# A change to a kernel

A Trainium2 kernel in raw Bass. Each change is traced through the code before it is run; then its result is given, and at the end why.

## The inputs

From the reference program:

~~~python
kernel_name = 'mk_conv_preact_d2_conv_nchw64_r2_cadf5b'
~~~

The reference program's inputs, by name, type and shape:

~~~text
x: float32 [8, 32, 128, 128]
L0_conv_depthwise_weights: float32 [32, 1, 3, 3]
L0_conv_pointwise_weights: float32 [32, 32, 1, 1]
L0_conv_attention_weights: float32 [32, 32]
L0_conv_global_attention_weight: float32 [32, 32]
L1_conv_w_off: float32 [64, 32, 3, 3]
L1_conv_w_conv: float32 [32, 32, 3, 3]
L1_conv_b_conv: float32 [32]
~~~

## The kernel

This version passes the check below. Parts that the changes do not touch are left out, as marked.

~~~python
import concourse.bass as bass
from concourse import mybir
from contextlib import ExitStack
def deformable_preact_kernel(nc, x, dw_w, pw_w, att_w, glob_w, off_w, conv_w, conv_b, out):
    fp32 = mybir.dt.float32
    int32 = mybir.dt.int32
    ALU = mybir.AluOpType
    ACT = mybir.ActivationFunctionType
    AX = mybir.AxisListType.X
    NB, C, H, W = x.shape
    Q = C
    P = 4 * Q
    BL = H // 4
    WP = W + 2
    HQ, WQ = H // 2, W // 2
    WQP = WQ + 2
    KR = 8
    NK = HQ // KR
    NG = BL // 4
    CH = KR * WQ
    TAPS = 9
    EPS = 1e-5
    DMA = 16
    LOADS, COPIES, QUADS = 4, 2, 16
    A_MOVES, B_MOVES = 16, 4
    STORES = [5, 4]
    NEXT_CONV1 = [[0, 1], [2, 3], [4], [5], [6], [7], [], []]
    LAST_CONV2 = [[], [], [0], [1], [2], [3], [4, 5], [6, 7]]
    END_CONV2 = [[], [], [0, 1], [2, 3], [4, 5], [6, 7], [], []]
    NEXT_STATS = [[], [0, 1], [2, 3], [4], [5], [6, 7], [], []]
    LAST_ADDS = LAST_CONV2
    END_ADDS = END_CONV2
    X1_NORM = 6
    CONV2_SETUP = 0
    CONV2_BIAS = 1
    ctx = ExitStack()
    with ctx:
        def sb(name, shape, dt=fp32):
            return ctx.enter_context(nc.sbuf_tensor(name, shape, dt))
        def pb(name, shape):
            return ctx.enter_context(nc.psum_tensor(name, shape, fp32))
        def sem(name):
            return ctx.enter_context(nc.semaphore(name))
        xa = sb("xa", [P, BL, WP])
        xb = sb("xb", [P, BL + 1, WP])
        mapa = sb("mapa", [P, BL, WP])
        mapb = sb("mapb", [P, BL + 1, WP])
        x1a = [sb(f"x1a{n}", [P, BL + 1, WP]) for n in range(3)]
# ... lines 49 to 54 left out
        mapped = sb("mapped", [P, HQ, WQ])
# ... lines 56 to 60 left out
        w2 = sb("w2", [P, 3, 2 * C])
# ... lines 62 to 109 left out
        c2_ps = [pb(f"c2_ps{n}", [P, 4 * W]) for n in range(2)]
# ... lines 111 to 113 left out
        s_setup = {e: sem(f"setup_{e}") for e in ("pool", "dve", "act", "pe")}
        cleared = sem("pads_cleared")
        xa_loaded = [sem(f"xa_loaded{n}") for n in range(2)]
        xb_copied = [sem(f"xb_copied{n}") for n in range(2)]
        x1b_copied = [sem(f"x1b_copied{n}") for n in range(2)]
        quad_x1 = [sem(f"x1_quads_loaded{n}") for n in range(2)]
        mapa_moved = [sem(f"mapa_moved{n}") for n in range(4)]
        mapb_moved = [sem(f"mapb_moved{n}") for n in range(4)]
        stored = [sem(f"stored{n}") for n in range(2)]
        x_pads = sem("x_pads")
        x1_pads = sem("x1_pads")
        map_pads = sem("map_pads")
        x_mean = sem("x_mean")
        x1_mean = sem("x1_mean")
# ... lines 128 to 136 left out
        conv1_done = sem("conv1_done")
        x1_ready = sem("x1_ready")
        off_done = sem("off_done")
# ... lines 140 to 144 left out
        mapped_ready = sem("mapped_ready")
        conv2_done = sem("conv2_done")
        out_ready = sem("out_ready")
# ... lines 148 to 158 left out
        pool_step = sem("pool_step")
        GENERAL_STEPS = 200
        NS = H // 32
        def by_pairs(rows, r0, c0):
            a = rows[:, r0:r0 + 1, c0:c0 + WQ]
            step = list(rows[:, 0:2, 0:1].ap[1])[0]
            return bass.AP(tensor=a.tensor, offset=a.offset,
                           ap=[list(a.ap[0]), [step, 2], [2 * step, KR // 2], [1, WQ]])
        def every_other_3(rows, r0):
            a = rows[:, r0:r0 + 1, 0:WQ]
            step = list(rows[:, 0:2, 0:1].ap[1])[0]
            return bass.AP(tensor=a.tensor, offset=a.offset,
                           ap=[list(a.ap[0]), [1, 3], [2 * step, KR // 2], [1, WQ]])
        def split(tile):
            return tile.rearrange("p (n j) w -> p n j w", n=2)
        block = ctx.enter_context(nc.Block())
        @block.sync
        def _(sp):
# ... lines 177 to 181 left out
            HB = BL // 2
            def wait_apart(sem_, value):
                if not (isinstance(value, int) and value <= 0):
                    sp.wait_ge(sem_, value)
                    sp.sem_inc(sp_step, 1)
            def load_xa(i, half):
                rows = x[i].rearrange("c (b r) w -> c b r w", r=4)
                b = slice(half * HB, half * HB + HB)
                for q in range(4):
                    sp.dma_start(xa[Q * q:Q * q + Q, b, 1:W + 1], rows[:, b, q, :]).then_inc(xa_loaded[half], DMA)
            def copy_xb(half):
                b, e = half * HB, half * HB + HB
                sp.dma_start(xb[0:2 * Q, b + 1:e + 1, :], xa[2 * Q:P, b:e, :]).then_inc(xb_copied[half], DMA)
                sp.dma_start(xb[2 * Q:P, b:e, :], xa[0:2 * Q, b:e, :]).then_inc(xb_copied[half], DMA)
            def copy_x1b(par, half):
                b, e = half * HB, half * HB + HB
                sp.dma_start(x1b[0:2 * Q, b:e, :], x1a[par][2 * Q:P, b:e, :]).then_inc(x1b_copied[half], DMA)
                sp.dma_start(x1b[2 * Q:P, b:e, :], x1a[par][0:2 * Q, b + 1:e + 1, :]).then_inc(x1b_copied[half], DMA)
            def move_quads(par, half):
                for wh in range(2):
                    for hh in range(2):
                        p = Q * (2 * wh + hh)
                        c0, c1, d0 = (0, WQ + 1, 1) if wh == 0 else (WQ - 1, W, 0)
                        for q in range(4):
                            lo, hi = (0, 8) if half == 0 else (8, 17 if q < 2 else 16)
                            if hh == 0 and q == 0:
                                lo = max(lo, 1)
                            if hh == 1 and q == 1:
                                hi = min(hi, 16)
                            sp.dma_start(x1_quads[p:p + Q, 4 * lo + q:4 * (hi - 1) + q + 1:4, d0:d0 + c1 - c0],
                                         x1a[par][Q * q:Q * q + Q, HQ // 4 * hh + lo:HQ // 4 * hh + hi,
                                                  1 + c0:1 + c1]).then_inc(quad_x1[half], DMA)
            def move_mapa(dc):
                for wh in range(2):
                    for hh in range(2):
                        p = Q * (2 * wh + hh)
                        b = HQ // 4 * hh + 4 * dc
                        for q in range(4):
                            sp.dma_start(mapa[Q * q:Q * q + Q, b:b + 4, 1 + WQ * wh:1 + WQ * wh + WQ],
                                         mapped[p:p + Q, 16 * dc + q:16 * dc + q + 13:4, :])\
                              .then_inc(mapa_moved[dc], DMA)
            def move_mapb(i, dc):
                wait_apart(mapa_moved[dc], A_MOVES * DMA * (i + 1))
                for hh in range(2):
                    b = HQ // 4 * hh + 4 * dc
                    sp.dma_start(mapb[0:2 * Q, b + 1:b + 5, :], mapa[2 * Q:P, b:b + 4, :])\
                      .then_inc(mapb_moved[dc], DMA)
                    sp.dma_start(mapb[2 * Q:P, b:b + 4, :], mapa[0:2 * Q, b:b + 4, :])\
                      .then_inc(mapb_moved[dc], DMA)
            def store(i, par, part):
                image = out[i].rearrange("c (b r) w -> c b r w", r=4)
                b, e = part * HB, part * HB + HB
                for q in range(1, 4):
                    sp.dma_start(image[:, b:e, q - 1, :], x1a[par][Q * q:Q * q + Q, b:e, 1:W + 1])\
                      .then_inc(stored[part], DMA)
                b0, e0 = (1, HB) if part == 0 else (HB, BL)
                sp.dma_start(image[:, b0 - 1:e0 - 1, 3, :], x1a[par][0:Q, b0:e0, 1:W + 1]).then_inc(stored[part], DMA)
                if part == 0:
                    sp.dma_start(image[:, BL - 1:BL, 3, :], x1a[par][0:Q, BL:BL + 1, 1:W + 1])\
                      .then_inc(stored[part], DMA)
            sp.dma_start(w_off_sb, off_w.rearrange("o c a b -> o (c a b)")).then_inc(l1_load, DMA)
            sp.dma_start(w_conv_sb, conv_w.rearrange("o c a b -> o (c a b)")).then_inc(l1_load, DMA)
# ... lines 244 to 249 left out
            for half in range(2):
                sp.wait_ge(xa_loaded[half], LOADS * DMA)
                copy_xb(half)
            sp.wait_ge(conv1_done, 5)
            load_xa(1, 0)
            sp.wait_ge(x1_ready, 5)
            copy_x1b(0, 0)
            sp.wait_ge(conv1_done, 8)
            load_xa(1, 1)
            sp.wait_ge(x1_ready, 8)
            copy_x1b(0, 1)
            move_quads(0, 0)
            move_quads(0, 1)
            for half in range(2):
                sp.wait_ge(xa_loaded[half], 2 * LOADS * DMA)
                copy_xb(half)
            for i in range(NB):
                prev, nxt, after = i >= 1, i + 1 < NB, i + 2 < NB
                if prev:
                    sp.wait_ge(off_done, NK * i)
                    copy_x1b(i % 3, 1)
                    sp.wait_ge(map_pads, i)
                    for dc in range(3):
                        sp.wait_ge(mapped_ready, NK * (i - 1) + 2 * dc + 2)
                        move_mapa(dc)
                    for dc in range(2):
                        move_mapb(i - 1, dc)
                    sp.wait_ge(mapped_ready, NK * i)
                    move_mapa(3)
                    move_quads(i % 3, 1)
                    for dc in range(2, 4):
                        move_mapb(i - 1, dc)
                if after:
                    sp.wait_ge(conv1_done, 8 * (i + 1) + 5)
                    load_xa(i + 2, 0)
                if nxt:
                    sp.wait_ge(x1_ready, 8 * (i + 1) + 5)
                    sp.wait_ge(off_done, NK * i + 4)
                    copy_x1b((i + 1) % 3, 0)
                if after:
                    sp.wait_ge(xa_loaded[0], LOADS * DMA * (i + 3))
                    copy_xb(0)
                if prev and not nxt:
                    sp.wait_ge(out_ready, 8 * (i - 1) + 4)
                    store(i - 1, (i - 1) % 3, 0)
                if after:
                    sp.wait_ge(conv1_done, 8 * (i + 1) + 8)
                    load_xa(i + 2, 1)
                if nxt:
                    sp.wait_ge(x1_ready, 8 * (i + 1) + 8)
                    sp.wait_ge(mapped_ready, NK * i + 4)
                    move_quads((i + 1) % 3, 0)
                if prev and nxt:
                    sp.wait_ge(out_ready, 8 * (i - 1) + 4)
                    store(i - 1, (i - 1) % 3, 0)
                if after:
                    sp.wait_ge(xa_loaded[1], LOADS * DMA * (i + 3))
                    copy_xb(1)
                if prev:
                    sp.wait_ge(out_ready, 8 * i)
                    store(i - 1, (i - 1) % 3, 1)
            sp.wait_ge(map_pads, NB)
            for dc in range(4):
                sp.wait_ge(mapped_ready, NK * (NB - 1) + 2 * dc + 2)
                move_mapa(dc)
                move_mapb(NB - 1, dc)
            for part in range(2):
                sp.wait_ge(out_ready, 8 * (NB - 1) + 4 * part + 4)
                store(NB - 1, (NB - 1) % 3, part)
            for part in range(2):
                sp.wait_ge(stored[part], STORES[part] * DMA * NB)
            sp.wait_ge(is_far_ready, 1)
            with sp.If(sp.value_load(is_far[0:1, 0:1], min_val=0, max_val=1) != 0):
                with sp.Fori(0, NB) as b:
                    v = b + NB
                    wait_apart(conv1_done, 8 * v)
                    wait_apart(off_done, NK * v)
                    for half in range(2):
                        load_xa(b, half)
                    for half in range(2):
                        wait_apart(xa_loaded[half], LOADS * DMA * (v + 1))
                        copy_xb(half)
                    wait_apart(x1_ready, 8 * v + 8)
                    for half in range(2):
                        copy_x1b(0, half)
                    wait_apart(conv2_done, 8 * v)
                    wait_apart(map_pads, v + 1)
                    for k in range(NK):
                        for band in range(NS):
                            wait_apart(source_used, NK * NS * b + NS * k + band + 1)
                            for q in range(4):
                                for r in range(4):
                                    first = 8 * band + (r + 1) // 4
                                    sp.dma_start(source[Q * q:Q * q + Q, r:32:4, :],
                                                 x1a[0][Q * ((r + 1) % 4):Q * ((r + 1) % 4) + Q,
                                                        first:first + 8, 1:W + 1]).then_inc(source_loaded, DMA)
                        if k % 2 == 1:
                            wait_apart(mapped_ready, NK * v + k + 1)
                            move_mapa(k // 2)
                            move_mapb(v, k // 2)
                    wait_apart(out_ready, 8 * v + 8)
                    for part in range(2):
                        store(b, 0, part)
                    for part in range(2):
                        wait_apart(stored[part], STORES[part] * DMA * (v + 1))
        @block.tensor
        def _(pe):
            pe.wait_ge(s_setup["pool"], 2)
            pe.wait_ge(s_setup["dve"], 2)
            nc.tensor.matmul(c1_ps[0][0:32, 0:32], soft_e[:, 1, :], ident[0:32, 0:32], start=True, stop=True)\
              .then_inc(s_setup["pe"], 1)
            pe.wait_ge(s_setup["dve"], 3)
            nc.tensor.matmul(c1_ps[1][0:32, 0:32], pw_sb, glob_t, start=True, stop=True).then_inc(s_setup["pe"], 1)
            pe.wait_ge(s_setup["dve"], 4)
            nc.tensor.matmul(c2_ps[0][:, 0:32], att_rep, pg, start=True, stop=True).then_inc(s_setup["pe"], 1)
            def transpose_l1_weights():
                pe.wait_ge(s_setup["dve"], 5)
                for t in range(TAPS):
                    nc.tensor.matmul(off_ps[0][:, 64 * t:64 * t + 64],
                                     off_rep[:, t, :, :].rearrange("p r c -> p (r c)"), ident, start=True, stop=True)
                for t in range(TAPS):
                    last = nc.tensor.matmul(off_ps[1][:, 32 * t:32 * t + 32],
                                            conv_rep[:, t, :, :].rearrange("p r c -> p (r c)"), ident[0:32, 0:32],
                                            start=True, stop=True)
                last.then_inc(s_setup["pe"], 1)
            def conv_group(bank, weights, rows_b, rows_a, g):
                b0 = 4 * g if g else 1
                n0 = 0 if g else W
                last = None
                for kx in range(3):
                    nc.tensor.matmul(bank[0:64, n0:4 * W], weights[:, kx, :], rows_b[:, b0:4 * g + 4, kx:kx + W],
                                     start=(kx == 0), stop=(kx == 2))
                    last = nc.tensor.matmul(bank[64:128, :], weights[:, kx, :], rows_a[:, 4 * g:4 * g + 4, kx:kx + W],
                                            start=(kx == 0), stop=(kx == 2))
                if g == 0:
                    for kx in range(3):
                        nc.tensor.matmul(bank[32:64, 0:W], weights[:, kx, C:2 * C], rows_b[:, 0, kx:kx + W],
                                         start=(kx == 0), stop=(kx == 2))
                        last = nc.tensor.matmul(bank[0:32, 0:W], weights[:, kx, 0:C], rows_b[:, BL, kx:kx + W],
                                                start=(kx == 0), stop=(kx == 2))
                return last
            def mean_sum(bank, col, weights, mean):
                last = None
                for t in range(2):
                    for kx in range(3):
                        last = nc.tensor.matmul(bank[64 * t:64 * t + 64, col:col + 1], weights[:, kx, :], mean[:, :],
                                                start=(kx == 0), stop=(kx == 2))
                return last
            def conv1(i, m):
                if m == 0:
                    if not (isinstance(i, int) and i == 0):
                        pe.wait_ge(bo_ready, i)
                    pe.wait_ge(w1_ready, i + 1)
                    mean_sum(c1_ps[1], 0, w1, mean_x).then_inc(b1_summed, 1)
                    pe.wait_ge(x_pads, i + 1)
                if m == 1:
                    pe.wait_ge(b1_ready, i + 1)
                if m >= 2:
                    pe.wait_ge(x1_ready, 8 * i + m - 1)
                conv_group(c1_ps[m % 2], w1, xb, xa, m).then_inc(conv1_done, 1)
            def offsets_bias(i, wpar, par):
                pe.wait_ge(wo_ready, i + 1)
                pe.wait_ge(x1_ready, 8 * i + 8)
                for kx in range(3):
                    last = nc.tensor.matmul(c1_ps[0][:, 0:1], wo[wpar][:, kx, :], mean_1[par][:, :],
                                            start=(kx == 0), stop=(kx == 2))
                last.then_inc(bo_summed, 1)
            def conv2_bias(i, par):
                pe.wait_ge(w2_ready, i + 1)
                if not (isinstance(i, int) and i == 0):
                    pe.wait_ge(out_ready, 8 * i)
                mean_sum(c2_ps[0], 0, w2, mean_1[par]).then_inc(b2_summed, 1)
            def conv2(i, m):
                if m == 0:
                    pe.wait_ge(b2_ready, i + 1)
                    for dc in range(4):
                        pe.wait_ge(mapa_moved[dc], A_MOVES * DMA * (i + 1))
                        pe.wait_ge(mapb_moved[dc], B_MOVES * DMA * (i + 1))
                if m >= 2:
                    pe.wait_ge(out_ready, 8 * i + m - 1)
                conv_group(c2_ps[m % 2], w2, mapb, mapa, m).then_inc(conv2_done, 1)
            def offsets(wpar, par, k):
                for n, rows in enumerate((x1a[par], x1b)):
                    for kx in range(3):
                        last = nc.tensor.matmul(off_ps[k % 2][:, CH * n:CH * n + CH], wo[wpar][:, kx, :],
                                                rows[:, 4 * k:4 * k + 4, kx:kx + W], start=(kx == 0), stop=(kx == 2))
                last.then_inc(off_done, 1)
            transpose_l1_weights()
            for m in range(NG):
                conv1(0, m)
            offsets_bias(0, 0, 0)
            for i in range(NB):
                prev, nxt = i >= 1, i + 1 < NB
                for k in range(NK):
# ... lines 444 to 446 left out
                        pe.wait_ge(off_used, NK * i + k - 1)
                    offsets(i % 2, i % 3, k)
                    if nxt:
                        for m in NEXT_CONV1[k]:
                            conv1(i + 1, m)
                    if prev:
                        if k == CONV2_BIAS:
                            conv2_bias(i - 1, (i - 1) % 3)
                        for m in (LAST_CONV2 if nxt else END_CONV2)[k]:
                            conv2(i - 1, m)
                if nxt:
                    offsets_bias(i + 1, (i + 1) % 2, (i + 1) % 3)
            conv2_bias(NB - 1, (NB - 1) % 3)
            for m in range(8):
                conv2(NB - 1, m)
# ... lines 462 to 479 left out
        def _(act):
# ... lines 481 to 484 left out
            def fill(rows, mean):
                shape = [rows.shape[0]] + list(rows.shape[1:])
                value = mean
                for _ in shape[2:]:
                    value = value.unsqueeze(2)
                return act.activation(rows, value.broadcast_to(shape), ACT.Copy)
            def pad_x(i):
                act.wait_ge(x_mean, i + 1)
                for half in range(2):
                    act.wait_ge(xb_copied[half], COPIES * DMA * (i + 1))
                fill(xa[:, :, 0:WP:WP - 1], mean_x[:, :])
                fill(xb[:, :, 0:WP:WP - 1], mean_x[:, :])
                fill(xb[0:2 * Q, 0, 1:W + 1], mean_x[0:2 * Q, :])
                fill(xb[2 * Q:P, BL, 1:W + 1], mean_x[2 * Q:P, :]).then_inc(x_pads, 1)
            def pad_x1(i, par, half):
                act.wait_ge(x1_mean, i + 1)
                act.wait_ge(x1b_copied[half], COPIES * DMA * (i + 1))
                mean = mean_1[par]
                b, e = half * BL // 2, (half + 1) * BL // 2
                if half == 0:
                    fill(x1a[par][:, 0:BL // 2, 0:WP:WP - 1], mean[:, :])
                    fill(x1a[par][0:Q, 0, 1:W + 1], mean[0:Q, :])
                else:
                    fill(x1a[par][:, BL // 2:BL, 0:WP:WP - 1], mean[:, :])
                    fill(x1b[3 * Q:P, BL - 1, 1:W + 1], mean[3 * Q:P, :])
                fill(x1b[:, b:e, 0:WP:WP - 1], mean[:, :]).then_inc(x1_pads, 1)
            def pad_map(i, par):
                act.wait_ge(x1_mean, i + 1)
                if not (isinstance(i, int) and i == 0):
                    act.wait_ge(conv2_done, 8 * i)
                else:
                    act.wait_ge(s_setup["dve"], 6)
                mean = mean_1[par]
                fill(mapa[:, :, 0:WP:WP - 1], mean[:, :])
                fill(mapb[0:2 * Q, 0, :], mean[0:2 * Q, :])
                fill(mapb[2 * Q:P, BL, :], mean[2 * Q:P, :]).then_inc(map_pads, 1)
            def x1_group(i, par, m, reuse):
                if m == 0:
                    act.wait_ge(b1_summed, i + 1)
                    nc.scalar.activation(bias_1[:, :], c1_ps[1][:, 0:1], ACT.Identity, bias=mean_x[:, :],
                                         scale=-1.0).then_inc(b1_ready, 1)
                    act.wait_ge(b1_ready, i + 1)
                if reuse and m % 4 == 0:
                    act.wait_ge(stored[m // 4], STORES[m // 4] * DMA * (i - 2))
                act.wait_ge(conv1_done, 8 * i + m + 1)
                if m == 0:
                    nc.scalar.activation(x1a[par][0:Q, BL, 1:W + 1], c1_ps[0][0:Q, 0:W], ACT.Identity,
                                         bias=bias_1[0:Q, :])
                nc.scalar.activation(x1a[par][:, 4 * m:4 * m + 4, 1:W + 1],
                                     c1_ps[m % 2][:, :].rearrange("p (b w) -> p b w", b=4),
                                     ACT.Identity, bias=bias_1[:, :]).then_inc(x1_ready, 1)
            def offset_biases(i):
                if not (isinstance(i, int) and i == 0):
                    act.wait_ge(parts_ready, NK * i)
                act.wait_ge(bo_summed, i + 1)
                act.activation(bias_o[:, 0:1], c1_ps[0][:, 0:1], ACT.Copy, scale=-1.0).then_inc(bo_ready, 1)
                act.wait_ge(bo_ready, i + 1)
            def conv2_bias(i):
                act.wait_ge(b2_summed, i + 1)
                if isinstance(i, int) and i == 0:
                    act.wait_ge(b_load, 4 * DMA)
                act.activation(bias_2[:, :], c2_ps[0][:, 0:1], ACT.Identity, bias=conv_b_col[:, :],
                               scale=-1.0).then_inc(b2_ready, 1)
            def offset_parts(i, k):
                n = k % 2
                r0 = KR * k
                if NK * i + k >= 2:
                    act.wait_ge(mapped_ready, NK * i + k - 1)
                if k in (0, NK // 2 - 1):
                    act.wait_ge(clamped, 8 * i + (4 if k == 0 else 8))
                for odd in range(2):
                    act.activation(other_row[n][:, :, KR // 2 * odd:KR // 2 * odd + KR // 2, :],
                                   every_other_3(x1_quads, r0 + odd), ACT.Copy)
                act.activation(split(other_col[n][:, :, :]), by_pairs(x1_quads, r0 + 1, 0), ACT.Copy)
                act.wait_ge(off_done, NK * i + k + 1)
                act.activation(off_abs[n][:, :, :, :].rearrange("p a h w -> p (h w) a"),
                               off_ps[n][:, :].rearrange("p (w a) -> p w a", a=2), ACT.Abs,
                               bias=bias_o[:, 0:1]).then_inc(abs_ready, 1)
                act.wait_ge(abs_ready, NK * i + k + 1)
                act.activation(off_ps[n][:, :], off_ps[n][:, :], ACT.Relu, bias=bias_o[:, 0:1]).then_inc(parts_ready, 1)
            def sum_far(i, k):
                n = k % 2
                if NK * i + k >= 1:
                    act.wait_ge(beyond_ready, NK * i + k)
                act.activation(beyond[:, :], off_abs[n][:, :, :, :].rearrange("p a h w -> p (a h w)"), ACT.Relu,
                               bias=minus_one[:, :], accum_out=far[i % 2][:, k:k + 1]).then_inc(beyond_ready, 1)
            def clamp(i, part):
                act.wait_ge(quad_x1[part], QUADS * DMA * (i + 1))
                lo, hi = (0, HQ // 2) if part == 0 else (HQ // 2, HQ + 2)
                dst, src = (0, 1) if part == 0 else (HQ + 1, HQ)
                for q in ((0, 2) if part == 0 else (1, 3)):
                    d0 = 1 - q // 2
                    act.activation(x1_quads[Q * q:Q * q + Q, dst, d0:d0 + WQ + 1],
                                   x1_quads[Q * q:Q * q + Q, src, d0:d0 + WQ + 1], ACT.Copy).then_inc(clamped, 1)
                act.wait_ge(clamped, 8 * i + 4 * part + 2)
                act.activation(x1_quads[0:64, lo:hi, 0:1], x1_quads[0:64, lo:hi, 1:2], ACT.Copy).then_inc(clamped, 1)
                act.activation(x1_quads[64:128, lo:hi, WQ + 1:WQ + 2], x1_quads[64:128, lo:hi, WQ:WQ + 1],
                               ACT.Copy).then_inc(clamped, 1)
# ... lines 583 to 588 left out
            clamp(0, 0)
            pad_x(1)
            for i in range(NB):
                prev, nxt = i >= 1, i + 1 < NB
                for k in range(NK):
                    offset_parts(i, k)
                    if prev and k == CONV2_BIAS:
                        conv2_bias(i - 1)
                    groups = NEXT_CONV1[k] if nxt else []
                    for m in groups[:1]:
                        x1_group(i + 1, (i + 1) % 3, m, i + 1 >= 3)
                    sum_far(i, k)
                    for m in groups[1:]:
                        x1_group(i + 1, (i + 1) % 3, m, i + 1 >= 3)
                    if prev and k == 0:
                        pad_x1(i, i % 3, 1)
                    if k == 2:
                        clamp(i, 1)
                if nxt:
                    pad_x1(i + 1, (i + 1) % 3, 0)
                    offset_biases(i + 1)
                    clamp(i + 1, 0)
                if i + 2 < NB:
                    pad_x(i + 2)
                pad_map(i, i % 3)
            conv2_bias(NB - 1)
            act.wait_ge(is_far_ready, 1)
            with act.If(act.value_load(is_far[0:1, 0:1], min_val=0, max_val=1) != 0):
                with act.Fori(0, NB) as b:
                    v = b + NB
                    for part in range(2):
                        act.wait_ge(stored[part], STORES[part] * DMA * v)
                    pad_x(v)
                    for m in range(NG):
# ... lines 623 to 626 left out
                    for k in range(NK):
                        act.wait_ge(off_done, NK * v + k + 1)
                        act.wait_ge(mapped_ready, NK * v + k)
                        for a in range(2):
                            d = off_ps[k % 2][:, a:2 * CH:2].rearrange("p (h w) -> p h w", h=KR)
# ... lines 632 to 639 left out
        def _(pool):
# ... lines 641 to 655 left out
            def step(ins):
                steps[0] += 1
                ins.then_inc(pool_step, 1)
            def settle():
                pool.wait_ge(pool_step, pool_step_base + steps[0])
            for i in range(NB):
                for k in range(NK):
# ... lines 663 to 673 left out
                    settle()
                    pool.wait_ge(col_ready, NK * i + k + 1)
                    step(pool.tensor_tensor(side, side, other_row[n][:, 1, :, :], ALU.subtract))
                    settle()
                    step(pool.tensor_tensor(side, side, off_abs[n][:, 1, :, :], ALU.mult))
                    settle()
                    if i >= 1 and k % 2 == 0:
                        pool.wait_ge(mapa_moved[k // 2], A_MOVES * DMA * i)
                    pool.tensor_tensor(by_pairs(mapped, KR * k, 0), split(side), column,
                                       ALU.add).then_inc(mapped_ready, 1)
            pool.wait_ge(is_far_ready, 1)
            with pool.If(pool.value_load(is_far[0:1, 0:1], min_val=0, max_val=1) != 0):
                pool.iota(index, pattern=[[1, W]], base=0, channel_multiplier=0,
                          allow_small_or_imprecise_dtypes=True).then_inc(grid_ready, 1)
                for wh in range(2):
                    for hh in range(2):
                        q = slice(Q * (2 * wh + hh), Q * (2 * wh + hh) + Q)
                        pool.wait_ge(grid_ready, 1 + 2 * (2 * wh + hh))
                        pool.iota(split(grid[q, 0, :, :]), pattern=[[1, 2], [2, KR // 2], [0, WQ]], base=HQ * hh,
                                  channel_multiplier=0, allow_small_or_imprecise_dtypes=True).then_inc(grid_ready, 1)
# ... lines 694 to 696 left out
        def _(dve):
            steps = [0]
            base = [0]
            def step(ins):
                steps[0] += 1
                return ins.then_inc(dve_step, 1)
            def settle(apart=False):
                dve.wait_ge(dve_step, base[0] + steps[0])
                if apart:
                    dve.sem_inc(dve_step, 1)
                    steps[0] += 1
# ... lines 708 to 739 left out
            def copy_l1_weights():
                dve.wait_ge(l1_load, 2 * DMA)
                for r in range(4):
                    step(dve.tensor_copy(off_rep[:, :, r, :], w_off_sb.rearrange("p (c t) -> p t c", t=TAPS)))
                    step(dve.tensor_copy(conv_rep[:, :, r, :], w_conv_sb.rearrange("p (c t) -> p t c", t=TAPS)))
                settle()
                dve.sem_inc(s_setup["dve"], 1)
# ... lines 747 to 782 left out
            def x_stats(i, half):
                dve.wait_ge(xa_loaded[half], LOADS * DMA * (i + 1))
                for g in range(NG // 2 * half, NG // 2 * (half + 1)):
                    step(dve.bn_stats(stats_x[:, g, :], xa[:, 4 * g:4 * g + 4, 1:W + 1]))
            def x_norm(i):
                settle()
                if not (isinstance(i, int) and i == 0):
                    dve.wait_ge(x1_ready, 8 * i)
                norm(stats_x, mean_x, rstd_x)
                dve.sem_inc(x_mean, 1)
                step(dve.tensor_scalar(w1[:, :, :], w1_base[:, :, :], rstd_x[:, :], None, ALU.mult))
                settle()
                dve.tensor_tensor(w1[:, 1, :], w1[:, 1, :], centre_tap[:, :], ALU.add).then_inc(w1_ready, 1)
            def x1_stats(i, par, m):
                dve.wait_ge(x1_ready, 8 * i + m + 1)
                step(dve.bn_stats(stats_1[:, m, :], x1a[par][:, 4 * m:4 * m + 4, 1:W + 1]))
            def x1_norm(i, wpar, par):
                settle()
                norm(stats_1, mean_1[par], rstd_1[par])
                dve.sem_inc(x1_mean, 1)
                dve.tensor_scalar(wo[wpar][:, :, :], wo_base[:, :, :], rstd_1[par][:, :], None, ALU.mult)\
                   .then_inc(wo_ready, 1)
            def prepare_conv2(i, par):
                if not (isinstance(i, int) and i == 0):
                    dve.wait_ge(conv2_done, 8 * i)
                dve.tensor_scalar(w2[:, :, :], w2_base[:, :, :], rstd_1[par][:, :], None, ALU.mult)\
                   .then_inc(w2_ready, 1)
            def add_group(i, par, m):
                rows = x1a[par][:, 4 * m:4 * m + 4, 1:W + 1]
                dve.wait_ge(conv2_done, 8 * i + m + 1)
                if m == 0:
                    last_row = x1a[par][0:Q, BL, 1:W + 1]
                    dve.scalar_tensor_tensor(last_row, c2_ps[0][0:Q, 0:W], bias_2[0:Q, :], last_row, ALU.add, ALU.add)
                dve.scalar_tensor_tensor(rows, c2_ps[m % 2][:, :].rearrange("p (b w) -> p b w", b=4), bias_2[:, :],
                                         rows, ALU.add, ALU.add).then_inc(out_ready, 1)
            def deform(i, k):
                n = k % 2
                r0 = KR * k
                rows = off_ps[n][:, 0:2 * CH:2].bitcast(int32)
                cols = off_ps[n][:, 1:2 * CH:2].bitcast(int32)
                corner = other_row[n][:, 0, :, :]
                side = other_col[n][:, :, :]
                dve.wait_ge(parts_ready, NK * i + k + 1)
                for odd in range(2):
                    last = dve.copy_predicated(other_row[n][:, :, KR // 2 * odd:KR // 2 * odd + KR // 2, :],
                                               bass.AP(tensor=rows.tensor, offset=rows.offset + CH * odd,
                                                       ap=[list(rows.ap[0]), [0, 3], [W, KR // 2], [2, WQ]]),
                                               every_other_3(x1_quads, r0 + odd + 2))
                last.then_inc(row_selected, 1)
                step(dve.copy_predicated(split(side), split(cols.rearrange("p (h w) -> p h w", h=KR)),
                                         by_pairs(x1_quads, r0 + 1, 2)))
                dve.wait_ge(row_selected, NK * i + k + 1)
                dve.copy_predicated(corner, cols.rearrange("p (h w) -> p h w", h=KR), other_row[n][:, 2, :, :])\
                   .then_inc(off_used, 1)
                dve.wait_ge(off_used, NK * i + k + 1)
                settle()
                step(dve.tensor_tensor(corner, corner, side, ALU.subtract))
                settle()
                step(dve.tensor_tensor(corner, corner, off_abs[n][:, 0, :, :], ALU.mult))
                settle()
                dve.tensor_tensor(side, corner, side, ALU.add).then_inc(col_ready, 1)
# ... lines 844 to 855 left out
            for i in range(NB):
                prev, nxt, after = i >= 1, i + 1 < NB, i + 2 < NB
                for k in range(NK):
# ... lines 859 to 861 left out
                        prepare_conv2(i - 1, (i - 1) % 3)
                    if k == 2 and prev:
                        dve.wait_ge(beyond_ready, NK * i)
                        step(dve.reduce_max(far_image[:, i - 1:i], far[(i - 1) % 2][:, :], AX))
                    deform(i, k)
                    if nxt:
                        for m in NEXT_STATS[k]:
                            x1_stats(i + 1, (i + 1) % 3, m)
                    if prev:
                        for m in (LAST_ADDS if nxt else END_ADDS)[k]:
                            add_group(i - 1, (i - 1) % 3, m)
                    if after and k == 4:
                        x_stats(i + 2, 0)
                if after:
                    x_stats(i + 2, 1)
                    x_norm(i + 2)
# ... lines 878 to 886 left out
            def hat(c, source_index, at):
                dve.tensor_scalar(neg_hat[:, :, :], c, source_index, None, ALU.subtract).then_inc(hat_step, 1)
                dve.wait_ge(hat_step, at + 1)
                dve.scalar_tensor_tensor(dist[:, :, :], neg_hat[:, :, :], -1.0, neg_hat[:, :, :],
                                         ALU.mult, ALU.max).then_inc(hat_step, 1)
                dve.wait_ge(hat_step, at + 2)
                dve.tensor_scalar(neg_hat[:, :, :], dist[:, :, :], -1.0, 0.0, ALU.add, ALU.min).then_inc(hat_step, 1)
                dve.wait_ge(hat_step, at + 3)
            def general_chunk(b, k):
                v = b + NB
                total = by_pairs(mapped, KR * k, 0)
                dve.wait_ge(off_used, NK * v + k + 1)
                if k % 2 == 0:
                    dve.wait_ge(mapa_moved[k // 2], A_MOVES * DMA * v)
                step(dve.tensor_tensor(coord[:, :, :, :], coord[:, :, :, :], grid[:, :, :, :], ALU.add))
                settle()
                step(dve.tensor_scalar(coord[:, 0, :, :], coord[:, 0, :, :], float(KR * k), 0.0, ALU.add, ALU.max))
                step(dve.tensor_scalar(coord[:, 1, :, :], coord[:, 1, :, :], 0.0, float(W - 1), ALU.max, ALU.min))
                settle()
                step(dve.tensor_scalar(coord[:, 0, :, :], coord[:, 0, :, :], float(H - 1), None, ALU.min))
# ... lines 907 to 954 left out
_INS = ['x', 'L0_conv_depthwise_weights', 'L0_conv_pointwise_weights', 'L0_conv_attention_weights',
        'L0_conv_global_attention_weight', 'L1_conv_w_off', 'L1_conv_w_conv', 'L1_conv_b_conv']
_OUTS = [((8, 32, 128, 128), 'float32')]
def kernel(**inputs):
# ... lines 959 to 964 left out
    for name in _INS:
        a = _np.ascontiguousarray(inputs[name])
        arrays[f"in_{name}_dram"] = a
        args.append(nc.dram_tensor(f"in_{name}_dram", a.shape, _mybir.dt.from_np(a.dtype), kind="ExternalInput").ap())
    for i, (shape, dtype) in enumerate(_OUTS):
        dt = _mybir.dt.from_np(_np.dtype(dtype))
        args.append(nc.dram_tensor(f"out_{i}_dram", shape, dt, kind="ExternalOutput").ap())
# ... lines 972 to 975 left out
~~~

## The check

Each version is built for the chip and then run in the instruction-level simulator with its race detector on. The run must end, and the outputs must be finite and agree with the reference within bounds. A version can fail by a data race, a semaphore race, a deadlock, NaN or inf, wrong values, a read of memory that it has not written, or a refusal by the build. The simulator fills memory that was never written with NaN and refuses most reads of bytes that still belong to an earlier tile.

## Change 1, to the kernel above

~~~diff
--- before.py
+++ after.py
@@ -22,17 +22,14 @@
     EPS = 1e-5
     DMA = 16
     LOADS, COPIES, QUADS = 4, 2, 16
-    A_MOVES, B_MOVES = 16, 4
+    A_MOVES, B_MOVES = 16, 2
     STORES = [5, 4]
-    NEXT_CONV1 = [[0, 1], [2, 3], [4], [5], [6], [7], [], []]
-    LAST_CONV2 = [[], [], [0], [1], [2], [3], [4, 5], [6, 7]]
-    END_CONV2 = [[], [], [0, 1], [2, 3], [4, 5], [6, 7], [], []]
-    NEXT_STATS = [[], [0, 1], [2, 3], [4], [5], [6, 7], [], []]
-    LAST_ADDS = LAST_CONV2
-    END_ADDS = END_CONV2
-    X1_NORM = 6
-    CONV2_SETUP = 0
-    CONV2_BIAS = 1
+    NEXT_CONV1 = [[], [0, 1], [2, 3], [4, 5], [6, 7], [], [], []]
+    LAST_CONV2 = [[], [], [], [0], [1], [2, 3], [4, 5], [6, 7]]
+    CONV2_GROUPS = [0, 1, 4, 5, 2, 3, 6, 7]
+    STORE_AFTER = [6, 8]
+    X1_NORM = 5
+    CONV2_SETUP = 2
     ctx = ExitStack()
     with ctx:
         def sb(name, shape, dt=fp32):
@@ -117,8 +114,8 @@
         xb_copied = [sem(f"xb_copied{n}") for n in range(2)]
         x1b_copied = [sem(f"x1b_copied{n}") for n in range(2)]
         quad_x1 = [sem(f"x1_quads_loaded{n}") for n in range(2)]
-        mapa_moved = [sem(f"mapa_moved{n}") for n in range(4)]
-        mapb_moved = [sem(f"mapb_moved{n}") for n in range(4)]
+        mapa_moved = [sem(f"mapa_moved{n}") for n in range(2)]
+        mapb_copied = [sem(f"mapb_copied{n}") for n in range(2)]
         stored = [sem(f"stored{n}") for n in range(2)]
         x_pads = sem("x_pads")
         x1_pads = sem("x1_pads")
@@ -211,23 +208,25 @@
                             sp.dma_start(x1_quads[p:p + Q, 4 * lo + q:4 * (hi - 1) + q + 1:4, d0:d0 + c1 - c0],
                                          x1a[par][Q * q:Q * q + Q, HQ // 4 * hh + lo:HQ // 4 * hh + hi,
                                                   1 + c0:1 + c1]).then_inc(quad_x1[half], DMA)
-            def move_mapa(dc):
-                for wh in range(2):
-                    for hh in range(2):
-                        p = Q * (2 * wh + hh)
-                        b = HQ // 4 * hh + 4 * dc
-                        for q in range(4):
-                            sp.dma_start(mapa[Q * q:Q * q + Q, b:b + 4, 1 + WQ * wh:1 + WQ * wh + WQ],
-                                         mapped[p:p + Q, 16 * dc + q:16 * dc + q + 13:4, :])\
-                              .then_inc(mapa_moved[dc], DMA)
-            def move_mapb(i, dc):
-                wait_apart(mapa_moved[dc], A_MOVES * DMA * (i + 1))
-                for hh in range(2):
-                    b = HQ // 4 * hh + 4 * dc
-                    sp.dma_start(mapb[0:2 * Q, b + 1:b + 5, :], mapa[2 * Q:P, b:b + 4, :])\
-                      .then_inc(mapb_moved[dc], DMA)
-                    sp.dma_start(mapb[2 * Q:P, b:b + 4, :], mapa[0:2 * Q, b:b + 4, :])\
-                      .then_inc(mapb_moved[dc], DMA)
+            def move_mapa(half):
+                for q in range(4):
+                    for wh in range(2):
+                        for hh in range(2):
+                            p = Q * (2 * wh + hh)
+                            b = HQ // 4 * hh + HQ // 8 * half
+                            r = HQ // 2 * half + q
+                            sp.dma_start(mapa[Q * q:Q * q + Q, b:b + HQ // 8, 1 + WQ * wh:1 + WQ * wh + WQ],
+                                         mapped[p:p + Q, r:r + HQ // 2 - 3:4, :]).then_inc(mapa_moved[half], DMA)
+            def copy_mapb(half):
+                n = HQ // 8 * WP
+                lower = mapa[2 * Q:P, :, :].rearrange("p (h b) w -> p h (b w)", h=2)
+                upper = mapa[0:2 * Q, :, :].rearrange("p (h b) w -> p h (b w)", h=2)
+                to_lower = mapb[0:2 * Q, 1:BL + 1, :].rearrange("p (h b) w -> p h (b w)", h=2)
+                to_upper = mapb[2 * Q:P, 0:BL, :].rearrange("p (h b) w -> p h (b w)", h=2)
+                sp.dma_start(to_lower[:, :, n * half:n * half + n], lower[:, :, n * half:n * half + n])\
+                  .then_inc(mapb_copied[half], DMA)
+                sp.dma_start(to_upper[:, :, n * half:n * half + n], upper[:, :, n * half:n * half + n])\
+                  .then_inc(mapb_copied[half], DMA)
             def store(i, par, part):
                 image = out[i].rearrange("c (b r) w -> c b r w", r=4)
                 b, e = part * HB, part * HB + HB
@@ -268,53 +267,52 @@
                 if prev:
                     sp.wait_ge(off_done, NK * i)
                     copy_x1b(i % 3, 1)
+                    sp.wait_ge(mapped_ready, NK * i)
+                    move_quads(i % 3, 1)
+                    if i >= 2:
+                        sp.wait_ge(conv2_done, 8 * (i - 1))
+                    move_mapa(1)
                     sp.wait_ge(map_pads, i)
-                    for dc in range(3):
-                        sp.wait_ge(mapped_ready, NK * (i - 1) + 2 * dc + 2)
-                        move_mapa(dc)
-                    for dc in range(2):
-                        move_mapb(i - 1, dc)
-                    sp.wait_ge(mapped_ready, NK * i)
-                    move_mapa(3)
-                    move_quads(i % 3, 1)
-                    for dc in range(2, 4):
-                        move_mapb(i - 1, dc)
+                    for half in range(2):
+                        sp.wait_ge(mapa_moved[half], A_MOVES * DMA * i)
+                        copy_mapb(half)
+                if i >= 2:
+                    sp.wait_ge(out_ready, 8 * (i - 1))
+                    store(i - 2, (i - 2) % 3, 1)
                 if after:
-                    sp.wait_ge(conv1_done, 8 * (i + 1) + 5)
+                    sp.wait_ge(conv1_done, 8 * (i + 1) + 4)
                     load_xa(i + 2, 0)
-                if nxt:
-                    sp.wait_ge(x1_ready, 8 * (i + 1) + 5)
-                    sp.wait_ge(off_done, NK * i + 4)
-                    copy_x1b((i + 1) % 3, 0)
-                if after:
-                    sp.wait_ge(xa_loaded[0], LOADS * DMA * (i + 3))
-                    copy_xb(0)
-                if prev and not nxt:
-                    sp.wait_ge(out_ready, 8 * (i - 1) + 4)
-                    store(i - 1, (i - 1) % 3, 0)
-                if after:
                     sp.wait_ge(conv1_done, 8 * (i + 1) + 8)
                     load_xa(i + 2, 1)
                 if nxt:
                     sp.wait_ge(x1_ready, 8 * (i + 1) + 8)
                     sp.wait_ge(mapped_ready, NK * i + 4)
                     move_quads((i + 1) % 3, 0)
-                if prev and nxt:
-                    sp.wait_ge(out_ready, 8 * (i - 1) + 4)
+                    copy_x1b((i + 1) % 3, 0)
+                if after:
+                    for half in range(2):
+                        sp.wait_ge(xa_loaded[half], LOADS * DMA * (i + 3))
+                        copy_xb(half)
+                sp.wait_ge(mapped_ready, NK * i + 4)
+                if prev:
+                    sp.wait_ge(conv2_done, 8 * (i - 1) + 4)
+                else:
+                    sp.wait_ge(s_setup["dve"], 6)
+                move_mapa(0)
+                if prev:
+                    sp.wait_ge(out_ready, 8 * (i - 1) + STORE_AFTER[0])
                     store(i - 1, (i - 1) % 3, 0)
-                if after:
-                    sp.wait_ge(xa_loaded[1], LOADS * DMA * (i + 3))
-                    copy_xb(1)
-                if prev:
-                    sp.wait_ge(out_ready, 8 * i)
-                    store(i - 1, (i - 1) % 3, 1)
+            sp.wait_ge(mapped_ready, NK * NB)
+            sp.wait_ge(conv2_done, 8 * (NB - 1))
+            move_mapa(1)
             sp.wait_ge(map_pads, NB)
-            for dc in range(4):
-                sp.wait_ge(mapped_ready, NK * (NB - 1) + 2 * dc + 2)
-                move_mapa(dc)
-                move_mapb(NB - 1, dc)
+            for half in range(2):
+                sp.wait_ge(mapa_moved[half], A_MOVES * DMA * NB)
+                copy_mapb(half)
+            sp.wait_ge(out_ready, 8 * (NB - 1))
+            store(NB - 2, (NB - 2) % 3, 1)
             for part in range(2):
-                sp.wait_ge(out_ready, 8 * (NB - 1) + 4 * part + 4)
+                sp.wait_ge(out_ready, 8 * (NB - 1) + STORE_AFTER[part])
                 store(NB - 1, (NB - 1) % 3, part)
             for part in range(2):
                 sp.wait_ge(stored[part], STORES[part] * DMA * NB)
@@ -343,10 +341,11 @@
                                     sp.dma_start(source[Q * q:Q * q + Q, r:32:4, :],
                                                  x1a[0][Q * ((r + 1) % 4):Q * ((r + 1) % 4) + Q,
                                                         first:first + 8, 1:W + 1]).then_inc(source_loaded, DMA)
-                        if k % 2 == 1:
+                        if k % 4 == 3:
                             wait_apart(mapped_ready, NK * v + k + 1)
-                            move_mapa(k // 2)
-                            move_mapb(v, k // 2)
+                            move_mapa(k // 4)
+                            wait_apart(mapa_moved[k // 4], A_MOVES * DMA * (v + 1))
+                            copy_mapb(k // 4)
                     wait_apart(out_ready, 8 * v + 8)
                     for part in range(2):
                         store(b, 0, part)
@@ -422,12 +421,12 @@
             def conv2(i, m):
                 if m == 0:
                     pe.wait_ge(b2_ready, i + 1)
-                    for dc in range(4):
-                        pe.wait_ge(mapa_moved[dc], A_MOVES * DMA * (i + 1))
-                        pe.wait_ge(mapb_moved[dc], B_MOVES * DMA * (i + 1))
+                    for half in range(2):
+                        pe.wait_ge(mapa_moved[half], A_MOVES * DMA * (i + 1))
+                        pe.wait_ge(mapb_copied[half], B_MOVES * DMA * (i + 1))
                 if m >= 2:
                     pe.wait_ge(out_ready, 8 * i + m - 1)
-                conv_group(c2_ps[m % 2], w2, mapb, mapa, m).then_inc(conv2_done, 1)
+                conv_group(c2_ps[m % 2], w2, mapb, mapa, CONV2_GROUPS[m]).then_inc(conv2_done, 1)
             def offsets(wpar, par, k):
                 for n, rows in enumerate((x1a[par], x1b)):
                     for kx in range(3):
@@ -450,9 +449,9 @@
                         for m in NEXT_CONV1[k]:
                             conv1(i + 1, m)
                     if prev:
-                        if k == CONV2_BIAS:
+                        if k == CONV2_SETUP:
                             conv2_bias(i - 1, (i - 1) % 3)
-                        for m in (LAST_CONV2 if nxt else END_CONV2)[k]:
+                        for m in LAST_CONV2[k]:
                             conv2(i - 1, m)
                 if nxt:
                     offsets_bias(i + 1, (i + 1) % 2, (i + 1) % 3)
@@ -592,7 +591,7 @@
                 prev, nxt = i >= 1, i + 1 < NB
                 for k in range(NK):
                     offset_parts(i, k)
-                    if prev and k == CONV2_BIAS:
+                    if prev and k == CONV2_SETUP:
                         conv2_bias(i - 1)
                     groups = NEXT_CONV1[k] if nxt else []
                     for m in groups[:1]:
@@ -601,6 +600,7 @@
                     for m in groups[1:]:
                         x1_group(i + 1, (i + 1) % 3, m, i + 1 >= 3)
                     if prev and k == 0:
+                        pad_map(i - 1, (i - 1) % 3)
                         pad_x1(i, i % 3, 1)
                     if k == 2:
                         clamp(i, 1)
@@ -610,7 +610,7 @@
                     clamp(i + 1, 0)
                 if i + 2 < NB:
                     pad_x(i + 2)
-                pad_map(i, i % 3)
+            pad_map(NB - 1, (NB - 1) % 3)
             conv2_bias(NB - 1)
             act.wait_ge(is_far_ready, 1)
             with act.If(act.value_load(is_far[0:1, 0:1], min_val=0, max_val=1) != 0):
@@ -677,8 +677,8 @@
                     settle()
                     step(pool.tensor_tensor(side, side, off_abs[n][:, 1, :, :], ALU.mult))
                     settle()
-                    if i >= 1 and k % 2 == 0:
-                        pool.wait_ge(mapa_moved[k // 2], A_MOVES * DMA * i)
+                    if i >= 1 and k % 4 == 0:
+                        pool.wait_ge(mapa_moved[k // 4], A_MOVES * DMA * i)
                     pool.tensor_tensor(by_pairs(mapped, KR * k, 0), split(side), column,
                                        ALU.add).then_inc(mapped_ready, 1)
             pool.wait_ge(is_far_ready, 1)
@@ -808,7 +808,8 @@
                 dve.tensor_scalar(w2[:, :, :], w2_base[:, :, :], rstd_1[par][:, :], None, ALU.mult)\
                    .then_inc(w2_ready, 1)
             def add_group(i, par, m):
-                rows = x1a[par][:, 4 * m:4 * m + 4, 1:W + 1]
+                g = CONV2_GROUPS[m]
+                rows = x1a[par][:, 4 * g:4 * g + 4, 1:W + 1]
                 dve.wait_ge(conv2_done, 8 * i + m + 1)
                 if m == 0:
                     last_row = x1a[par][0:Q, BL, 1:W + 1]
@@ -865,10 +866,10 @@
                         step(dve.reduce_max(far_image[:, i - 1:i], far[(i - 1) % 2][:, :], AX))
                     deform(i, k)
                     if nxt:
-                        for m in NEXT_STATS[k]:
+                        for m in NEXT_CONV1[k]:
                             x1_stats(i + 1, (i + 1) % 3, m)
                     if prev:
-                        for m in (LAST_ADDS if nxt else END_ADDS)[k]:
+                        for m in LAST_CONV2[k]:
                             add_group(i - 1, (i - 1) % 3, m)
                     if after and k == 4:
                         x_stats(i + 2, 0)
@@ -896,8 +897,8 @@
                 v = b + NB
                 total = by_pairs(mapped, KR * k, 0)
                 dve.wait_ge(off_used, NK * v + k + 1)
-                if k % 2 == 0:
-                    dve.wait_ge(mapa_moved[k // 2], A_MOVES * DMA * v)
+                if k % 4 == 0:
+                    dve.wait_ge(mapa_moved[k // 4], A_MOVES * DMA * v)
                 step(dve.tensor_tensor(coord[:, :, :, :], coord[:, :, :, :], grid[:, :, :, :], ALU.add))
                 settle()
                 step(dve.tensor_scalar(coord[:, 0, :, :], coord[:, 0, :, :], float(KR * k), 0.0, ALU.add, ALU.max))
~~~

### Trace

1. Hunks in order.
 - Constants: `B_MOVES` becomes 2; new `NEXT_CONV1`, `LAST_CONV2`, `CONV2_GROUPS`, `STORE_AFTER`; `X1_NORM=5`, `CONV2_SETUP=2`.
 - Semaphores: `mapa_moved` has 2 entries, `mapb_copied` replaces `mapb_moved`.
 - `move_mapa(half)` and `copy_mapb(half)` replace the quarter moves.
 - The SP loop and tail are reordered; the general path moves at `k % 4 == 3`.
 - PE: new waits, group order and bias slot. ACT: `pad_map(i-1)` at k=0 of trip i.
 - Pool and DVE waits go by half; DVE adds go by `CONV2_GROUPS`; stats go by `NEXT_CONV1`.

2. Geometry. Q=32, BL=32, WP=130, HQ=WQ=64, NK=NG=8, NB=8. `move_mapa(0)` takes hh=0 to blocks 0-7 and hh=1 to 16-23; its source rows q..q+28 by 4 give 8 rows. Half 1 takes source rows 32-63 to blocks 8-15 and 24-31. Each half issues 4*2*2=16 DMAs, which matches `A_MOVES`. Half 0 needs mapped rows 0-31, which are chunks 0-3, and `mapped_ready` at NK*i+4 covers them.

3. `copy_mapb`: n=8*130=1040, each h part is 2080 elements. Half 0 copies source blocks 0-7 and 16-23 to `mapb[0:64]` blocks 1-8 and 17-24, and to `mapb[64:128]` at the same blocks. The merged (b w) is contiguous, partitions stay in dim 0, and the free size matches on both sides. Two DMAs per half match `B_MOVES=2`. Together with the two padded rows, `mapb` is fully covered.

4. Does `move_mapa(0)` for image i overwrite rows conv2(i-1) still needs? It waits `conv2_done` 8(i-1)+4. The first four groups are 0,1,4,5, so blocks 0-7 and 16-23 are finished. The remaining 2,3,6,7 read blocks 8-15 and 24-31 of `mapa`. `mapb` is untouched by this move, and its copy from `mapa` ended before conv2(i-1, 0) started, by the `mapb_copied` wait. Disjoint.

5. `move_mapa(1)` for image i-1 waits `conv2_done` 8(i-1), so conv2(i-2) is over; for i=1 there is no earlier conv2. The removed `map_pads` wait in front of the moves leaves them unordered with `pad_map`. The fills write columns 0 and 129, the moves columns 1-128, so no byte is shared. `copy_mapb`, which reads whole rows, still follows `sp.wait_ge(map_pads, i)` and the `mapa_moved` wait of its own half.

6. First image: could `move_mapa(0)` write setup memory too early? `sp.wait_ge(s_setup["dve"], 6)` is the wait that `pad_map(0)` uses, and `mapped_ready` 4 orders it after ACT, DVE and PE work of the first chunks. Any overlay in `lay_out_l1_weights` is left out.

7. Counts. Half 0 moves run in i=0..7, giving 8*256. Half 1 runs in i=1..7 plus the tail, again 8. `mapb_copied`: 7+1 times 32. Stores, part 0: images 0..6 in the loop and 7 in the tail; part 1: 0..5 in the loop, then 6, 7. All agree with the general path's v=NB+b.

8. Can a wait be met by a later image's increments? Conv2(i-1,0) waits `mapa_moved[0]` 256*i; the next 256 start only after `conv2_done` 8(i-1)+4. Pool's wait at (i,0) precedes `mapped_ready` NK*i+4, which gates that same move. Half 1 is gated by `mapped_ready` NK*(i+1). ACT's `stored[0]` wait of 80*(i-1) at k=1 precedes `x1_ready` 8(i+1)+8, which SP needs before storing image i-1 part 0. `stored[1]` gets its next image only in trip i+1. No mixing.

9. Store contents. Part 0 holds blocks 0-15, groups 0-3, whose positions are 0,1,4,5; `STORE_AFTER[0]=6` covers the last. The BL row is added at m=0. Part 1 groups 4-7 sit at 2,3,6,7, and 8 covers them. `add_group` uses the same g as PE, with `c2_ps[m % 2]` on both.

10. xa/xb reload. `load_xa(i+2,0)` now follows 4 groups: those read blocks 0-15, exactly what half 0 overwrites. `copy_xb(0)` writes block 16, which group 4 reads, yet it now sits after `conv1_done` +8. Safe.

11. x1b and quads: the `off_done` NK*i+4 wait went away. `copy_x1b(...,0)` follows `mapped_ready` NK*i+4, and mapping chunk 3 goes through ACT's `off_done` wait for it. Blocks 0-15 are read by offset chunks 0-3 only. `move_quads` keeps its earlier conditions.

12. Deadlock, trip i=1. SP passes `off_done` 8, `mapped_ready` 8, moves half 1, waits `map_pads` 1. ACT at k=0 runs `offset_parts(1,0)`, whose clamp used quads issued in SP trip 0, then `pad_map(0)`; no SP result is needed beyond those. `pad_x1(1,...,1)` has its copy already issued.
 At k=1 PE runs conv1(2,0), and m=1 waits `b1_ready`, produced by ACT's m=0 group. At k=2 PE does conv1 m=2,3, needing `x1_ready` +1,+2 from ACT k=1, then the bias; ACT's bias wait precedes its groups 2,3 but PE needs neither. DVE's `prepare_conv2` precedes its k=2 deform. At k=3 conv2(0,0) needs the copied map, already issued by SP.

13. Middle trip i=3. SP stores image 1 part 1 after `out_ready` 16, complete in DVE trip 2, then waits conv1 group 3 at PE k=2. ACT k=3 needs that part-1 store for image 4: it is before the conv1 wait. DVE's k=4 `x_stats(5,0)` needs the xa load, gated only by PE k=2. SP then needs `conv2_done` 20 (PE k=5) and `out_ready` 22 (k=6); none of those waits on SP's later work. Pool at (4,0) needs that half-0 move and gets it.

14. Last trip: SP takes `mapped_ready` 60, `conv2_done` 52, `out_ready` 54; the tail takes 64 and 56, then `map_pads` 8 from ACT after its loop. PE finishes conv2(7) with the tail copies. No cycle.

15. Statistics and parameters: stats 6,7 come at k=4 and `X1_NORM=5` (its use left out) follows. `mean_1[(i+1)%3]` last held image i-2, whose `pad_map` ran in ACT trip i-1. `bias_2` and `c2_ps[0]` are guarded by `out_ready` 8(i-1) before `mean_sum`. The Trainium skill's PSUM page counts any two engines in one bank and quadrant as a collision; here conv2(i,m) waits `out_ready` for m-2, so PE and DVE use different banks.

16. General path: `k % 4 == 3` moves each half after its four chunks, with `mapa_moved` awaited through `wait_apart`; `general_chunk` waits at k=0 and 4 for 256*v. Parts are left out, nothing printed conflicts.

17. Forecast: no fault stands. The riskiest new access is the early half-0 move under a running conv2, closed by `sp.wait_ge(conv2_done, 8 * (i - 1) + 4)` with the order `[0, 1, 4, 5, 2, 3, 6, 7]`. The version should pass; the residual doubt is in unseen setup overlays.

Verdict before the run: it passes the check (chance of passing: 88 in 100).

### Result

The version passed the check. It also gave the right result on a Trainium2 chip.

## Why change 1 passed

A near version failed with a data race:

~~~text
RaceCondition: Single-core race (core 0)
READ(mapped) without proper synchronization with prior op WRITE(mapped) which is Pool instruction #378, but this READ is only synchronized with Pool instructions through #372. The current op is SDMA packets on HWDGE queue of SP (qSPDynamicHW) engines 0,1,2,3,4,5,6,7,8,9,10,11,12,13,14,15 (#703 on engine 0).
Prior Instruction I-5757 :  PL TensorTensor wait:S[pool_step]>=302 out=[dt.float32@mapped_set+1536:[[4096, 128], [64, 2], [128, 4], [1, 64]]] in=[dt.float32@other_col1_set:[[512, 128], [1, 512]], dt.float32@other_row1_set+512:[[1536, 128], [1, 512]]] op=AluOpType.add  update:S[mapped_ready]++1
[cut]
~~~

From that version to this one:

~~~diff
--- before.py
+++ after.py
@@ -294,8 +294,8 @@
                         sp.wait_ge(xa_loaded[half], LOADS * DMA * (i + 3))
                         copy_xb(half)
+                sp.wait_ge(mapped_ready, NK * i + 4)
                 if prev:
                     sp.wait_ge(conv2_done, 8 * (i - 1) + 4)
                 else:
-                    sp.wait_ge(mapped_ready, NK * i + 4)
                     sp.wait_ge(s_setup["dve"], 6)
                 move_mapa(0)
~~~

The early half-0 move is the fragile place. `move_mapa(0)` reads rows 0-31 of `mapped`, chunks 0-3 of image i, so it needs `sp.wait_ge(mapped_ready, NK * i + 4)`. In this version that line stands outside both conditions. The rule comes from the code and the message: the read must wait for the Pool write of chunk 3.

The near version kept this wait only in the `else`, for i=0. In trips 1 to 6 the same wait under `if nxt`, before `move_quads`, still covered the move. In the last trip, i=7, `nxt` is false. The preceding waits reach only `mapped_ready` 56 and `conv2_done` 52, not 60.

The message fits. The Pool write has offset 1536 in `mapped`, which is 3*8*64, chunk 3. Pool #378 is unsynchronised, while the read is ordered only through #372, likely chunk 2's final add. The message does not name the image; the code makes the last one likely. The PE chain behind `conv2_done` 52 evidently orders less than chunk 3.

The other side, overwriting `mapa` under a running conv2, is closed by `conv2_done` 8*(i-1)+4 and the order `[0, 1, 4, 5, 2, 3, 6, 7]`: the remaining groups read blocks 8-15 and 24-31.

The trace in hindsight. The forecast was right. Step 2 decides the source side ("`mapped_ready` at NK*i+4 covers them"), step 14 carries it to the last trip with 60, and step 4 closes the destination side. Step 17 ranked the `mapa` overwrite as riskiest; the near version's failure was on the `mapped` read, which step 2 had closed. Steps 6, 15 and 16 rested partly on left-out lines: the setup overlays, the use of `X1_NORM`, and the rest of the general path; step 12's place for `prepare_conv2` did too. The passing run settles the setup overlay doubt for this check. It does not show whether the inputs entered the far branch.

To carry over. When a DMA that reads a producer's buffer is moved into a loop with conditional blocks, list the waits before it on the first, middle and last trips. A wait held only inside `if nxt` can hide its absence until the last trip.
